# A change to a kernel

A Trainium2 kernel in Tile for eight cores. Each change is traced through the code before it is run; then its result is given, and at the end why.

## The inputs

From the reference program:

~~~python
kernel_name = 'mk_sandwich_d1_jaxref_r8_5de0bf'
~~~

The reference program's inputs, by name, type and shape, before any split over the cores:

~~~text
L0_attn_x: bfloat16 [4, 1024, 128]
L0_attn_ln_g: bfloat16 [128]
L0_attn_ln_b: bfloat16 [128]
L0_attn_wq: bfloat16 [128, 1024]
L0_attn_bq: bfloat16 [1024]
L0_attn_wk: bfloat16 [128, 1024]
L0_attn_bk: bfloat16 [1024]
L0_attn_wv: bfloat16 [128, 1024]
L0_attn_bv: bfloat16 [1024]
L0_attn_w0: bfloat16 [1024, 128]
L0_attn_b0: bfloat16 [128]
L0_ffn_router_w: bfloat16 [8, 128]
L0_ffn_lora_down: bfloat16 [8, 16, 128]
L0_ffn_lora_up: bfloat16 [8, 128, 16]
~~~

## The kernel

This version passes the check below.

~~~python
import concourse.bass as bass
import concourse.tile as tile
from concourse import mybir
from concourse.dve_ops import TENSOR_TENSOR_REDUCE_ADD_MIN
from concourse.kernels.custom_comms.operand import get_peer_info
from concourse.libnrt import PhysicalAddress
from concourse.replica_groups import logical_to_physical_core_id
BF = mybir.dt.bfloat16
F32 = mybir.dt.float32
U32 = mybir.dt.uint32
ALU = mybir.AluOpType
ACT = mybir.ActivationFunctionType
X = mybir.AxisListType.X
ET = mybir.EngineType
GROUPS = [list(range(8))]
EPS = 1e-5
NB = 8
NS = 5
NT = 2
ORDER = (4, 5, 0, 1, 2, 3, 6, 7)
def input_shard_spec():
    return {
        "L0_attn_x": (("core_a", "core_b"), None, None),
        "L0_attn_wq": (None, "hbm"),
        "L0_attn_wk": (None, "hbm"),
        "L0_attn_wv": (None, "hbm"),
        "L0_attn_bq": ("hbm",),
        "L0_attn_bk": ("hbm",),
    }
def _peer(arm, rank):
    phys = logical_to_physical_core_id(arm.logical - arm.logical % 8 + rank, arm.node_id_4)
    info = get_peer_info(arm.pa, PhysicalAddress.from_phys(phys, node_id=arm.node_id_4))
    return info.peer_pid, info.peer_routing_id, info.peer_dma_mask
def _engines_between(arm, src, dst):
    base = arm.logical - arm.logical % 8
    a, b = (PhysicalAddress.from_phys(logical_to_physical_core_id(base + r, arm.node_id_4), node_id=arm.node_id_4)
            for r in (src, dst))
    return bin(get_peer_info(a, b).peer_dma_mask).count("1")
class Clock:
    def __init__(self):
        self.pe = self.dve = self.act = self.pool = 0.0
        self.s = [0.0] * NS
        self.si = 0
        self.tp = [0.0] * NT
        self.ti = 0
        self.o = 0.0
    def misc(self, until):
        self.s[self.si] = until
        self.si = (self.si + 1) % NS
    def on(self, eng, ns, after=0.0):
        t = max(getattr(self, eng), self.pe, after) + ns
        setattr(self, eng, t)
        return t
def kernel(tc, ins, outs):
    nc = tc.nc
    x_d, out_d = ins["L0_attn_x"], outs[0]
    half_v = nc.vector.snap(nc.vector.partition_id() % 2)
    def col(d):
        return d[:].rearrange("(c p) -> p c", p=128)
    import contextlib
    es = contextlib.ExitStack()
    with es:
        cp = es.enter_context(tc.sbuf_pool(name="const", bufs=1))
        wp = es.enter_context(tc.sbuf_pool(name="work", bufs=2))
        jp = es.enter_context(tc.sbuf_pool(name="junkp", bufs=4))
        ptp = es.enter_context(tc.sbuf_pool(name="pt", bufs=6))
        ps_s = es.enter_context(tc.psum_pool(name="ps_s", bufs=NS))
        ps_t = es.enter_context(tc.psum_pool(name="ps_t", bufs=NT))
        ps_o = es.enter_context(tc.psum_pool(name="ps_o", bufs=1))
        snd = [cp.tile([128, 2, 128], BF, name=f"snd{t}") for t in range(4)]
        rcv = [cp.tile([128, 128], BF, name=f"rcv{t}") for t in range(4)]
        gb = [cp.tile([128, 8, 128], BF, name=f"gb{t}") for t in range(4)]
        weffs = cp.tile([128, 128], BF, name="weffs")
        weffr = cp.tile([128, 2, 128], BF, name="weffr")
        x_sb = cp.tile([128, NB, 128], BF, name="x_sb")
        xv = x_d[0].rearrange("(t p) e -> p t e", p=128)
        wq = cp.tile([128, 512], BF, name="wq")
        wk = cp.tile([128, 512], BF, name="wk")
        wv = cp.tile([128, 512], BF, name="wv")
        small = cp.tile([128, 18], BF, name="small")
        w0 = cp.tile([128, 8, 128], BF, name="w0")
        b0b = cp.tile([128, 128], BF, name="b0b")
        x_own = cp.tile([128, 4, 128], BF, name="x_own")
        rw = cp.tile([8, 128], BF, name="rw")
        ld = cp.tile([128, 128], BF, name="ld")
        lu = cp.tile([128, 8, 16], BF, name="lu")
        nc.scalar.preload_act_table_set("natural_log_exp_and_others")
        nc.sync.dma_start(out=x_sb[:, 4:8], in_=xv[:, 4:8])
        nc.sync.dma_start(out=wq[:], in_=ins["L0_attn_wq"][:, :])
        nc.scalar.dma_start(out=small[:, 0:1], in_=col(ins["L0_attn_ln_g"]))
        nc.scalar.dma_start(out=small[:, 1:2], in_=col(ins["L0_attn_ln_b"]))
        nc.sync.dma_start(out=wk[:], in_=ins["L0_attn_wk"][:, :])
        nc.sync.dma_start(out=x_sb[:, 0:4], in_=xv[:, 0:4])
        nc.scalar.dma_start(out=small[:, 2:6], in_=col(ins["L0_attn_bq"]))
        nc.scalar.dma_start(out=small[:, 6:10], in_=col(ins["L0_attn_bk"]))
        nc.sync.dma_start(out=wv[:], in_=ins["L0_attn_wv"][:, :])
        ident = cp.tile([128, 128], BF, name="ident")
        mask = cp.tile([128, 1024], BF, name="mask")
        maskT = cp.tile([128, 128], BF, name="maskT")
        emask = cp.tile([128, 8], F32, name="emask")
        epst = cp.tile([128, 2], F32, name="epst")
        qT = cp.tile([128, 4, 1024], BF, name="qT")
        kT = cp.tile([128, 4, 1024], BF, name="kT")
        qab = cp.tile([128, 8, 1024], BF, name="qab")
        kab = cp.tile([128, 8, 1024], BF, name="kab")
        orow = cp.tile([8, 1024], BF, name="orow")
        va = cp.tile([128, NB, 8, 65], BF, name="va")
        smallf = cp.tile([128, 10], F32, name="smallf")
        nc.vector.memset(mask[:, 512:1024], 0.0)
        nc.vector.memset(ident[:], 0.0)
        nc.vector.memset(epst[:, 0:1], EPS)
        nc.vector.memset(epst[:, 1:2], EPS * EPS)
        mhalf = cp.tile([128, 4], F32, name="mhalf")
        nc.vector.memset(mhalf[:], -0.5)
        nc.vector.memset(mask[:, 0:512], 0.0)
        zrow = cp.tile([8, 1024], BF, name="zrow")
        nc.vector.memset(maskT[:], 0.0)
        nc.vector.memset(qab[64:128, 0:4].rearrange("p c n -> p (c n)").bitcast(U32), 0)
        nc.gpsimd.affine_select(out=ident[:], in_=ident[:], compare_op=ALU.not_equal, fill=1.0,
                                base=0, pattern=[[-1, 128]], channel_multiplier=1)
        nc.gpsimd.affine_select(out=mask[:, 0:128], in_=mask[:, 0:128], compare_op=ALU.is_ge, fill=-1e30,
                                base=0, pattern=[[1, 128]], channel_multiplier=-1)
        nc.gpsimd.affine_select(out=maskT[:], in_=maskT[:], compare_op=ALU.is_ge, fill=-1e30,
                                base=0, pattern=[[-1, 128]], channel_multiplier=1)
        nc.gpsimd.memset(kab[64:128].rearrange("p c n -> p (c n)").bitcast(U32), 0)
        nc.gpsimd.memset(orow[:].bitcast(U32), 0x3F803F80)
        nc.gpsimd.memset(va[:, :, :, 64:65], 1.0)
        nc.gpsimd.memset(emask[:], 1.0)
        nc.gpsimd.affine_select(out=emask[:], in_=emask[:], compare_op=ALU.is_ge, fill=0.0,
                                base=0, pattern=[[-16, 8]], channel_multiplier=1)
        nc.gpsimd.affine_select(out=emask[:], in_=emask[:], compare_op=ALU.is_ge, fill=0.0,
                                base=15, pattern=[[16, 8]], channel_multiplier=-1)
        nc.gpsimd.tensor_copy(out=smallf[:, 0:2], in_=small[:, 0:2])
        nc.gpsimd.tensor_copy(out=smallf[:, 2:10], in_=small[:, 2:10])
        nc.scalar.dma_start(out=kab[64:65], in_=orow[:])
        nc.gpsimd.memset(qab[64:128, 4:8].rearrange("p c n -> p (c n)").bitcast(U32), 0)
        nmbs = [cp.tile([128, 2, 128], BF, name=f"nmb{k}") for k in range(3)]
        for t in nmbs:
            nc.gpsimd.memset(t[:].rearrange("p h c -> p (h c)").bitcast(U32), 0)
        mv = cp.tile([128, NB, 2], F32, name="mv")
        lnv = cp.tile([128, NB], F32, name="lnv")
        rs = cp.tile([128, NB], F32, name="rs")
        zn = cp.tile([128, NB, 128], BF, name="zn")
        xnT = cp.tile([128, NB * 128], BF, name="xnT")
        xhb = cp.tile([128, 4, 128], F32, name="xhb")
        mvo = cp.tile([128, 4, 2], F32, name="mvo")
        xc = cp.tile([128, 4, 128], F32, name="xc")
        own = cp.tile([128, 4, 128], F32, name="own")
        w0o = cp.tile([128, 4, 128], BF, name="w0o")
        weff = cp.tile([128, 128], BF, name="weff")
        rwT = cp.tile([128, 8], BF, name="rwT")
        luT = cp.tile([128, 128], BF, name="luT")
        coll = es.enter_context(tc.collective(replica_groups=GROUPS, sems=9,
                                              shared_outs=[r[:] for r in rcv] + [g[:] for g in gb] + [weffr[:]]))
        es.enter_context(tc.manual_schedule(engines={ET.PE, ET.Activation, ET.DVE}))
        warm = ps_s.tile([128, 512], F32, name="warm", tag="s")
        for _ in range(11):
            nc.tensor.matmul(warm[:], lhsT=mask[:, 512:640], rhs=mask[:, 512:1024], start=True, stop=True)
        def ln_stats(hh):
            ts = range(hh * 4, hh * 4 + 4)
            sts = []
            for t in ts:
                st = wp.tile([128, 6], F32, name="st", bufs=4)
                nc.vector.bn_stats(out=st[:], in_=x_sb[:, t])
                sts.append(st)
            for t, st in zip(ts, sts):
                nc.vector.bn_aggr(out=mv[:, t], in_=st[:])
            tsl = slice(hh * 4, hh * 4 + 4)
            nc.scalar.activation(out=lnv[:, tsl], in_=mv[:, tsl, 1], func=ACT.Ln, bias=epst[:, 1:2], scale=1.0 + EPS)
            nc.scalar.activation(out=rs[:, tsl], in_=lnv[:, tsl], func=ACT.Exp, scale=-0.5)
        def ln_apply(hh):
            pT = ps_s.tile([128, 4, 128], BF, name="pT", tag="s")
            for t in range(hh * 4, hh * 4 + 4):
                nc.vector.tensor_scalar(out=zn[:, t], in0=x_sb[:, t], scalar1=mv[:, t, 0:1], scalar2=rs[:, t:t + 1],
                                        op0=ALU.subtract, op1=ALU.mult)
                nc.tensor.transpose(pT[:, t - hh * 4], zn[:, t], ident[:])
                if hh == 1:
                    nc.tensor.matmul(warm[:, 0:192], lhsT=mask[:, 512:640], rhs=mask[:, 512:704], start=True, stop=True)
            if hh == 1:
                for _ in range(2):
                    nc.tensor.matmul(warm[:], lhsT=mask[:, 512:640], rhs=mask[:, 512:1024], start=True, stop=True)
            nc.scalar.activation(out=xnT[:, hh * 512:(hh + 1) * 512], in_=pT[:].rearrange("p t e -> p (t e)"),
                                 func=ACT.Identity, scale=smallf[:, 0:1], bias=smallf[:, 1:2])
        m = Clock()
        done = {}
        def head(c, hh):
            return c // 2 * 4 + hh * 2 + c % 2
        def less_busy():
            return "act" if m.act <= m.dve + 100 else "dve"
        def copy(out, in_, c_dve, c_act):
            eng = less_busy()
            (nc.scalar.copy if eng == "act" else nc.vector.tensor_copy)(out=out, in_=in_)
            t = m.on(eng, c_act if eng == "act" else c_dve, m.pe + 60)
            m.misc(t)
            return t
        def evac(eng, out, in_, bias):
            if eng == "act":
                nc.scalar.activation(out=out, in_=in_, func=ACT.Identity, bias=bias)
            else:
                nc.vector.tensor_scalar(out=out, in0=in_, scalar1=bias, scalar2=None, op0=ALU.add)
        def proj_qk(c, n):
            sl = slice(n * 512, (n + 1) * 512)
            for w, dst, b in ((wq, qT, 2), (wk, kT, 6)):
                p = ps_s.tile([128, 512], F32, name="pqk", tag="s")
                nc.tensor.matmul(p[:], lhsT=w[:, c * 128:(c + 1) * 128], rhs=xnT[:, sl], start=True, stop=True)
                m.pe = max(m.pe, m.s[m.si]) + 266
                eng = less_busy()
                evac(eng, dst[:, c, sl], p[:], smallf[:, b + c:b + 1 + c])
                m.s[m.si] = m.on(eng, 571 if eng == "act" else 658)
                m.si = (m.si + 1) % NS
            if c % 2:
                cs = slice(c - 1, c + 1)
                for hh in range(2):
                    hd = slice(head(c - 1, hh), head(c - 1, hh) + 2)
                    rows = slice(hh * 64, hh * 64 + 64)
                    nc.sync.dma_start(out=kab[0:64, hd, sl], in_=kT[rows, cs, sl])
                    nc.sync.dma_start(out=qab[0:64, hd, sl], in_=qT[rows, cs, sl])
                done["by head", c // 2, n] = max(m.act, m.dve) + 3500
            done["qk", c, n] = max(m.act, m.dve) + 60
        def proj_v(j):
            p = ps_t.tile([128, 512], F32, name="pv", tag="tp")
            nc.tensor.matmul(p[:], lhsT=xnT[:, j * 128:(j + 1) * 128], rhs=wv[:], start=True, stop=True)
            m.pe = max(m.pe, m.tp[m.ti]) + 266
            eng = less_busy()
            (nc.scalar.copy if eng == "act" else nc.vector.tensor_copy)(
                out=va[:, j, :, 0:64], in_=p[:].rearrange("p (h d) -> p h d", h=8))
            m.tp[m.ti] = m.on(eng, 478 if eng == "act" else 598)
            m.ti = (m.ti + 1) % NT
            done["v", j] = m.tp[m.ti - 1]
        nmb = {}
        nm1 = {}
        left = {}
        fin = []
        fin_done = set()
        ready = {}
        def visit(i, banks):
            w = (NB - i) * 128
            if i not in nmb:
                nmb[i] = nmbs[len(nmb) % 3]
                nm1[i] = wp.tile([128, 2, 4], F32, name="nm1") if w > 512 else None
            m.pe += 110
            segs = []
            for pair in banks:
                sps = [ps_s.tile([128, 512], F32, name="sp", tag="s") for _ in pair]
                m.pe = max(m.pe, m.s[m.si], m.s[(m.si + 1) % NS])
                o = 0
                for k in range(len(pair[0])):
                    for sp, bank in zip(sps, pair):
                        c, hh, s, n = bank[k]
                        rows = slice(hh * 64, hh * 64 + 64)
                        nc.tensor.matmul(sp[:, o:o + n], lhsT=qT[rows, c, i * 128:(i + 1) * 128],
                                         rhs=kT[rows, c, i * 128 + s:i * 128 + s + n], start=True, stop=True)
                        segs.append((sp[:, o:o + n], bank[k]))
                    m.pe += n * 0.513 + 4
                    o += n
                for bank in pair:
                    for (_, _, _, n) in bank:
                        m.on("dve", n * 1.04 + 78, m.pe + 100)
                    m.s[m.si] = m.dve + 80
                    m.si = (m.si + 1) % NS
            m.pe += 110
            for sp, (c, hh, s, n) in segs:
                k = hh * 2 + c % 2
                last = s + n == w
                junk = jp.tile([128, 512], BF, name="junk")
                nc.vector.custom_op(TENSOR_TENSOR_REDUCE_ADD_MIN, out=junk[:, 0:n], in0=sp,
                                    in1=mask[:, s:s + n], s0=3e38 if s == 0 else nm1[i][:, c // 2, k:k + 1], s1=-1.0,
                                    accum_out=(nmb if last else nm1)[i][:, c // 2, k:k + 1])
                if last:
                    left[i, c // 2] = left.get((i, c // 2), 4) - 1
                    if not left[i, c // 2]:
                        fin.append((m.dve + 500, i, c // 2))
        def finish_max(i, hf):
            fin_done.add((i, hf))
            isl = slice(i * 128, (i + 1) * 128)
            pm = ps_s.tile([128, 128], BF, name="pm", tag="s")
            nc.tensor.transpose(pm[:], nmb[i][:, hf], ident[:])
            m.pe += 70
            ready[i, hf] = m.pe + 1e5
            yield m.pe + 150
            nmr = wp.tile([4, 128], BF, name="nmr")
            copy(nmr[:], pm[0:4, :], 131, 158)
            nc.sync.dma_start(out=qab[64:65, 4 * hf:4 * hf + 4, isl], in_=nmr[:])
            ready[i, hf] = m.s[m.si - 1] + 2600
        hT = {}
        ho = {}
        state = {"o": None, "odd": False}
        def st_exp(i, blocks):
            isl = slice(i * 128, (i + 1) * 128)
            in_s = not a_q and state["odd"]
            state["odd"] = not state["odd"]
            tp = (ps_s if in_s else ps_t).tile([128, 4, 128], F32, name="tp", tag="s" if in_s else "tp")
            m.pe = max(m.pe, m.s[m.si] if in_s else m.tp[m.ti])
            for k, (c, hh, j) in enumerate(blocks):
                if j == i:
                    nc.tensor.matmul(tp[:, k], lhsT=ident[:], rhs=maskT[:], start=True, stop=False)
                    m.pe += 69
                nc.tensor.matmul(tp[:, k], lhsT=kab[:, head(c, hh), j * 128:(j + 1) * 128], rhs=qab[:, head(c, hh), isl],
                                 start=j != i, stop=True)
                m.pe += 69
            pt = ptp.tile([128, 4, 128], BF, name="pt")
            nc.scalar.activation(out=pt[:], in_=tp[:], func=ACT.Exp, scale=0.125)
            free = m.on("act", 478, m.pe + 100) + 150
            if in_s:
                m.misc(free)
            else:
                m.tp[m.ti] = free
                m.ti = (m.ti + 1) % NT
            return pt, m.act + 300
        def av(i, blocks, pt):
            for k, (c, hh, j) in enumerate(blocks):
                h = c * 2 + hh
                hx = h % 4
                if hx == 0 and j == i:
                    if a_q:
                        state["o"], state["os"] = ps_o.tile([128, 4, 65], F32, name="op"), None
                        m.pe = max(m.pe, m.o)
                    else:
                        state["o"], state["os"] = ps_s.tile([128, 4, 65], F32, name="op", tag="s"), m.si
                        m.pe = max(m.pe, m.s[m.si])
                        m.misc(m.pe + 3000)
                op = state["o"]
                nc.tensor.matmul(op[:, hx], lhsT=pt[:, k], rhs=va[:, j, h], start=j == i, stop=j == NB - 1)
                m.pe += 36
                if hx == 3 and j == NB - 1:
                    gens.append([norm(i, h // 4, op), 0.0])
                    step(gens[-1])
        def norm(i, g, op):
            if g == 0:
                ho[i] = wp.tile([128, 512], BF, name="ho")
            hov = ho[i][:, g * 256:(g + 1) * 256].rearrange("p (h d) -> p h d", h=4)
            rz = wp.tile([128, 4], F32, name="rz")
            rzb = rz[:].unsqueeze(2).to_broadcast([128, 4, 64])
            if not a_q:
                nc.vector.reciprocal(out=rz[:], in_=op[:, :, 64])
                nc.vector.tensor_tensor(out=hov, in0=op[:, :, 0:64], in1=rzb, op=ALU.mult)
                free = m.on("dve", 530, m.pe + 100)
                if state["os"] is None:
                    m.o = free
                else:
                    m.s[state["os"]] = free
                yield free + 100
            else:
                oe = wp.tile([128, 4, 65], F32, name="oe")
                nc.scalar.copy(out=oe[:], in_=op[:])
                m.o = m.on("act", 268, m.pe + 100) + 80
                yield m.o
                nc.vector.reciprocal(out=rz[:], in_=oe[:, :, 64])
                nc.gpsimd.tensor_tensor(out=hov, in0=oe[:, :, 0:64], in1=rzb, op=ALU.mult)
                m.on("dve", 94)
                yield m.on("pool", 570, m.dve + 100) + 100
            if g == 1:
                last_tail = tail(i)
                if i == ORDER[-1]:
                    state["first"] = True
                yield from last_tail
        gens = []
        def step(g):
            try:
                g[1] = next(g[0])
            except StopIteration:
                gens.remove(g)
        def out_proj(t, bb, po):
            for c in range(4):
                nc.tensor.matmul(po[:, bb], lhsT=hT[t][:, bb, c], rhs=w0o[:, c], start=c == 0, stop=c == 3)
            m.pe += 4 * 69
        def tail(i):
            t = i // 2
            first = t not in hT
            if first:
                hT[t] = wp.tile([128, 2, 4, 128], BF, name="hT")
            last = i == ORDER[-1]
            if last:
                po = ps_s.tile([128, 2, 128], F32, name="po", tag="s")
                out_proj(t, 1 - i % 2, po)
                m.misc(m.pe + 1e4)
            ph = ps_s.tile([128, 4, 128], BF, name="ph", tag="s")
            for c in range(4):
                nc.tensor.transpose(ph[:, c], ho[i][:, c * 128:(c + 1) * 128], ident[:])
            m.pe += 4 * 69
            yield m.pe + 150
            if last:
                nc.vector.tensor_copy(out=hT[t][:, i % 2, 0:2], in_=ph[:, 0:2])
                nc.scalar.copy(out=hT[t][:, i % 2, 2:4], in_=ph[:, 2:4])
                m.on("dve", 200)
                te = m.on("act", 264)
                m.misc(te)
            else:
                te = copy(hT[t][:, i % 2], ph[:], 330, 478)
            if first:
                return
            yield te + 100
            if last:
                out_proj(t, i % 2, po)
            else:
                po = ps_s.tile([128, 2, 128], F32, name="po", tag="s")
                out_proj(t, 0, po)
                out_proj(t, 1, po)
            yield m.pe + 150
            nc.scalar.copy(out=snd[t][:], in_=po[:])
            ms, m.si = m.si, (m.si + 1) % NS
            m.s[ms] = m.on("act", 270, m.pe + 100) + 500
            sent = m.act
            yield m.act + 100
            nc.vector.tensor_tensor(out=own[:, t], in0=po[:, bass.ds(half_v, 1)].rearrange("p o e -> p (o e)"),
                                    in1=xhb[:, t], op=ALU.add)
            m.s[ms] = m.on("dve", 200) + 80
            for arm in tc.SwitchCoreId([ET.Pool], n=128):
                r = arm.logical % 8
                p = _peer(arm, r ^ 1)
                coll.remote_dma(rcv[t][:], snd[t][:, 1 - r % 2], remote_sem=coll.sems[t], pid=p[0], routing_id=p[1],
                                dma_engine_mask=p[2])
            coll.wait_inc(coll.sems[t], 16, acquire=[rcv[t][:]])
            m.on("pool", 500, sent)
            if last:
                state["first"] = False
            yield sent + 2000
            yield from post(t)
        def rsqrt(out, var):
            nc.gpsimd.tensor_scalar(out=out, in0=var, scalar1=EPS, scalar2=None, op0=ALU.add)
            nc.gpsimd.tensor_tensor(out=out, in0=out, in1=mhalf[:, 0:out.shape[1]], op=ALU.pow)
        def sum_sq(in_, name):
            sq = wp.tile([128, 128], BF, name="sq", bufs=4)
            ss = wp.tile([128, 1], F32, name=name, bufs=4)
            nc.scalar.activation(out=sq[:], in_=in_, func=ACT.Square, accum_out=ss[:])
            return ss
        def rstd(ss, bias, name):
            r = wp.tile([128, 1], F32, name=name, bufs=4)
            nc.scalar.activation(out=r[:], in_=ss[:], func=ACT.Ln, bias=bias, scale=1.0 / 128)
            nc.scalar.activation(out=r[:], in_=r[:], func=ACT.Exp, scale=-0.5)
            return r
        def post(t):
            e, en, c_tt = (nc.vector, "dve", 202) if not a_q else (nc.gpsimd, "pool", 381)
            y = wp.tile([128, 128], F32, name="y", bufs=4)
            e.tensor_tensor(out=y[:], in0=own[:, t], in1=rcv[t][:], op=ALU.add)
            yield m.on(en, c_tt) + 100
            r1 = rstd(sum_sq(y[:], "ssy"), epst[:, 0:1], "ry")
            yield m.on("act", 750) + 100
            xb = wp.tile([128, 128], BF, name="xb", bufs=4)
            x1 = wp.tile([128, 128], F32, name="x1", bufs=4)
            nc.vector.scalar_tensor_tensor(out=xb[:], in0=y[:], scalar=r1[:], in1=xc[:, t], op0=ALU.mult, op1=ALU.add)
            nc.vector.scalar_tensor_tensor(out=x1[:], in0=y[:], scalar=r1[:], in1=x_own[:, t], op0=ALU.mult,
                                           op1=ALU.add)
            yield m.on("dve", 420) - 100
            pz = ps_s.tile([128, 128], BF, name="pz", tag="s")
            nc.tensor.transpose(pz[:], xb[:], ident[:])
            m.pe += 70
            ssx = sum_sq(xb[:], "ssx")
            eb = wp.tile([128, 1], F32, name="eb", bufs=4)
            nc.gpsimd.tensor_scalar(out=eb[:], in0=ssx[:], scalar1=EPS / 128, scalar2=EPS * EPS, op0=ALU.mult, op1=ALU.add)
            m.on("act", 200)
            yield m.pe + 150
            xT = wp.tile([128, 128], BF, name="xT", bufs=4)
            yield copy(xT[:], pz[:], 131, 158) + 100
            if t == 0:
                z = wp.tile([128, 128], BF, name="z")
                rz = rstd(ssx, epst[:, 0:1], "rzz")
                nc.gpsimd.tensor_scalar(out=z[:], in0=xb[:], scalar1=rz[:], scalar2=None, op0=ALU.mult)
                m.on("act", 500)
                yield m.on("pool", 500, m.act) + 100
                pz = ps_s.tile([128, 128], BF, name="pz", tag="s")
                nc.tensor.transpose(pz[:], z[:], ident[:])
                m.pe += 70
                yield m.pe + 150
                zT = wp.tile([128, 128], BF, name="zT")
                yield copy(zT[:], pz[:], 131, 158) + 100
                yield from gates(zT)
            while not state.get("weff"):
                yield m.pe + 1000
            pf = ps_s.tile([128, 128], F32, name="pf", tag="s")
            nc.tensor.matmul(pf[:], lhsT=xT[:], rhs=weff[:], start=True, stop=False)
            nc.tensor.matmul(pf[:], lhsT=xT[:], rhs=ident[:], start=False, stop=True)
            m.pe += 140
            yield m.pe + 150
            if a_q or b_q:
                f = wp.tile([128, 128], F32, name="f", bufs=4)
                yield copy(f[:], pf[:], 198, 158) + 100
            else:
                f = pf
                m.misc(m.pe + 2000)
            r3 = rstd(sum_sq(f[:], "ssf"), eb[:], "rf")
            yield m.on("act", 750) + 100
            nc.vector.scalar_tensor_tensor(out=gb[t][:, 0], in0=f[:], scalar=r3[:], in1=x1[:], op0=ALU.mult, op1=ALU.add)
            m.on("dve", 202)
            for arm in tc.SwitchCoreId([ET.Pool], n=128):
                r = arm.logical % 8
                if r == 0:
                    n = sum(_engines_between(arm, s, 0) for s in range(1, 8))
                    coll.wait_inc(coll.sems[4 + t], n, acquire=[gb[t][:, 1:8]])
                else:
                    p = _peer(arm, 0)
                    coll.remote_dma(gb[t][:, r], gb[t][:, 0], remote_sem=coll.sems[4 + t], pid=p[0], routing_id=p[1],
                                    dma_engine_mask=p[2])
            state.setdefault("stored", []).append(t)
        def store(t):
            ov = out_d[:, :, :].rearrange("b (t h p) e -> t h p b e", h=2, p=128)[t]
            for arm in tc.SwitchCoreId([ET.SP], n=128):
                if arm.logical % 8 == 0:
                    for h in range(2):
                        nc.sync.dma_start(out=ov[h], in_=gb[t][:].rearrange("p (b h) e -> h p b e", h=2)[h])
        def prep_late():
            nc.sync.dma_start(out=w0[:], in_=ins["L0_attn_w0"][:, :].rearrange("(c p) e -> p c e", p=128))
            nc.sync.dma_start(out=small[:, 10:18], in_=col(ins["L0_attn_bv"]))
            nc.sync.dma_start(out=b0b[:], in_=ins["L0_attn_b0"][:].partition_broadcast(128))
            half_s = nc.sync.snap(nc.sync.partition_id() % 2)
            nc.sync.dma_start(out=x_own[:], in_=x_d[0].rearrange("(t h p) e -> h p t e", h=2, p=128)[bass.ds(half_s, 1)]
                              .rearrange("o p t e -> (o p) t e"))
            nc.sync.dma_start(out=rw[:], in_=ins["L0_ffn_router_w"][:, :])
            nc.sync.dma_start(out=ld[:], in_=ins["L0_ffn_lora_down"][:, :, :].rearrange("e r h -> (e r) h"))
            nc.sync.dma_start(out=lu[:], in_=ins["L0_ffn_lora_up"][:, :, :].rearrange("e h r -> h e r"))
            yield m.pe + 7000
            bvb = cp.tile([128, 8, 128], BF, name="bvb")
            ro = cp.tile([128, 4], F32, name="ro")
            nc.vector.tensor_copy(out=mvo[:], in_=mv[:].rearrange("p (t h) s -> p t h s", h=2)[:, :, bass.ds(half_v, 1)]
                                  .rearrange("p t o s -> p t (o s)"))
            rsqrt(ro[:], mvo[:, :, 1])
            nc.gpsimd.tensor_copy(out=bvb[:], in_=small[:, 10:18].unsqueeze(2).to_broadcast([128, 8, 128]))
            nc.vector.tensor_copy(out=w0o[:], in_=w0[:, bass.ds(half_v * 4, 4)])
            mw = cp.tile([128, 6], F32, name="mw")
            nc.vector.tensor_reduce(out=mw[:, 0:4], in_=w0o[:], axis=X, op=ALU.add)
            nc.gpsimd.tensor_scalar(out=mw[:, 0:4], in0=mw[:, 0:4], scalar1=1.0 / 128, scalar2=None, op0=ALU.mult)
            nc.gpsimd.tensor_tensor(out=w0o[:], in0=w0o[:], in1=mw[:, 0:4].unsqueeze(2).to_broadcast([128, 4, 128]),
                                    op=ALU.subtract)
            nc.gpsimd.tensor_tensor(out=xc[:], in0=x_own[:], in1=mvo[:, :, 0:1].to_broadcast([128, 4, 128]),
                                    op=ALU.subtract)
            m.on("pool", 5000)
            m.on("dve", 900)
            yield m.pool + 200
            pb = ps_s.tile([128, 128], F32, name="pb", tag="s")
            for c in range(8):
                nc.tensor.matmul(pb[:], lhsT=bvb[:, c], rhs=w0[:, c], start=c == 0, stop=c == 7)
            m.pe += 8 * 69
            yield m.pe + 150
            bias = cp.tile([128, 128], F32, name="bias")
            nc.vector.tensor_tensor(out=bias[:], in0=pb[:], in1=b0b[:], op=ALU.add)
            m.misc(m.on("dve", 202))
            yield m.dve + 100
            nc.vector.tensor_reduce(out=mw[:, 4:5], in_=bias[:], axis=X, op=ALU.add)
            nc.gpsimd.tensor_scalar(out=mw[:, 5:6], in0=mw[:, 4:5], scalar1=-1.0 / 128, scalar2=None, op0=ALU.mult)
            nc.gpsimd.tensor_scalar(out=bias[:], in0=bias[:], scalar1=mw[:, 5:6], scalar2=None, op0=ALU.add)
            for s in (i // 2 for i in ORDER[::2]):
                nc.gpsimd.tensor_scalar(out=xhb[:, s], in0=xc[:, s], scalar1=ro[:, s:s + 1], scalar2=None, op0=ALU.mult)
                nc.gpsimd.tensor_tensor(out=xhb[:, s], in0=xhb[:, s], in1=bias[:], op=ALU.add)
            m.on("dve", 202)
            m.on("pool", 4000, m.dve)
            yield m.pe + 300
            prw = ps_s.tile([128, 136], BF, name="prw", tag="s")
            nc.tensor.transpose(prw[:, 0:8], rw[:], ident[0:8, 0:8])
            nc.tensor.transpose(prw[:, 8:136], lu[:].rearrange("p e r -> p (e r)"), ident[:])
            m.pe += 140
            yield m.pe + 150
            luf = cp.tile([128, 128], F32, name="luf")
            nc.scalar.copy(out=rwT[:], in_=prw[:, 0:8])
            nc.scalar.activation(out=luf[:], in_=prw[:, 8:136], func=ACT.Identity, accum_out=mw[:, 4:5])
            m.misc(m.on("act", 300))
            nc.gpsimd.tensor_scalar(out=mw[:, 5:6], in0=mw[:, 4:5], scalar1=-1.0 / 128, scalar2=None, op0=ALU.mult)
            nc.gpsimd.tensor_scalar(out=luT[:], in0=luf[:], scalar1=mw[:, 5:6], scalar2=None, op0=ALU.add)
        def gates(zT0):
            z0b = cp.tile([128, 128], BF, name="z0b")
            nc.gpsimd.tensor_copy(out=z0b[:], in_=zT0[:, 0:1].to_broadcast([128, 128]))
            yield m.on("pool", 200) + 100
            plg = ps_s.tile([128, 8], F32, name="plg", tag="s")
            nc.tensor.matmul(plg[:], lhsT=z0b[:], rhs=rwT[:], start=True, stop=True)
            lg = cp.tile([128, 8], F32, name="lg")
            nc.vector.tensor_copy(out=lg[:], in_=plg[:])
            top = cp.tile([128, 8], F32, name="top")
            nc.vector.max(out=top[:], in_=lg[:])
            neg = cp.tile([128, 1], F32, name="neg")
            nc.gpsimd.tensor_scalar(out=neg[:], in0=top[:, 0:1], scalar1=-1.0, scalar2=None, op0=ALU.mult)
            sel = cp.tile([128, 8], F32, name="sel")
            nc.gpsimd.tensor_scalar(out=sel[:], in0=lg[:], scalar1=top[:, 1:2], scalar2=None, op0=ALU.is_ge)
            m.on("dve", 350, m.pe + 100)
            yield m.on("pool", 300, m.dve) + 100
            ex = cp.tile([128, 8], F32, name="ex")
            nc.scalar.activation(out=ex[:], in_=lg[:], func=ACT.Exp, bias=neg[:])
            yield m.on("act", 193) + 100
            nc.gpsimd.tensor_tensor(out=ex[:], in0=ex[:], in1=sel[:], op=ALU.mult)
            em = cp.tile([128, 8], F32, name="em")
            nc.gpsimd.tensor_tensor(out=em[:], in0=ex[:], in1=emask[:], op=ALU.mult)
            yield m.on("pool", 400) + 100
            zs = cp.tile([128, 3], F32, name="zs")
            nc.vector.tensor_reduce(out=zs[:, 0:1], in_=ex[:], axis=X, op=ALU.add)
            nc.vector.tensor_reduce(out=zs[:, 1:2], in_=em[:], axis=X, op=ALU.add)
            nc.vector.reciprocal(out=zs[:, 2:3], in_=zs[:, 0:1])
            yield m.on("dve", 400) + 100
            ldg = cp.tile([128, 128], BF, name="ldg")
            nc.gpsimd.tensor_scalar(out=ldg[:], in0=ld[:], scalar1=zs[:, 1:2], scalar2=zs[:, 2:3], op0=ALU.mult,
                                    op1=ALU.mult)
            yield m.on("pool", 763) + 100
            pw = ps_s.tile([128, 128], F32, name="pw", tag="s")
            nc.tensor.matmul(pw[:], lhsT=ldg[:], rhs=luT[:], start=True, stop=True)
            nc.vector.tensor_copy(out=weffs[:], in_=pw[:])
            nc.gpsimd.tensor_copy(out=weffr[:, 0], in_=weffs[:])
            for arm in tc.SwitchCoreId([ET.Pool], n=128):
                p = _peer(arm, (arm.logical % 8) ^ 1)
                coll.remote_dma(weffr[:, 1], weffs[:], remote_sem=coll.sems[8], pid=p[0], routing_id=p[1],
                                dma_engine_mask=p[2])
            coll.wait_inc(coll.sems[8], 16, acquire=[weffr[:, 1]])
            yield m.on("pool", 700, m.dve) + 3000
            nc.vector.tensor_copy(out=weff[:], in_=weffr[:, bass.ds(half_v, 1)].rearrange("p o e -> p (o e)"))
            state["weff"] = True
            yield m.on("dve", 200) + 100
        def a_visits(i):
            w = (NB - i) * 128
            if w > 768:
                return [[[[(c, hh, s, min(512, w - s))] for hh in range(2)] for s in range(0, w, 512)] for c in range(4)]
            vis = [[[[(c, hh, 0, min(512, w))] for hh in range(2)] for c in cs] for cs in ((0, 1), (2, 3))] if w > 256 else []
            if w > 512 or w <= 256:
                s = 512 if w > 512 else 0
                per = 512 // (w - s)
                vis.append([[[(c, hh, s, w - s) for c in range(c0, min(4, c0 + per))] for hh in range(2)]
                            for c0 in range(0, 4, per)])
            return vis
        a_q = [(i, v) for i in ORDER[1:] for v in a_visits(i)]
        a_q = [(ORDER[0], [pair]) for v in a_visits(ORDER[0]) for pair in v] + a_q
        b_q = []
        for i in ORDER:
            blocks = [(c, hh, j) for c in range(4) for hh in range(2) for j in range(i, NB)]
            b_q += [(i, blocks[k:k + 4]) for k in range(0, len(blocks), 4)]
        c_q = [("qk", c, 1) for c in range(4)] + [("ln",)] + [("qk", c, 0) for c in range(4)]
        c_q += [("v", j) for j in range(7, -1, -1)]
        av_q = []
        def a_start():
            i, v = a_q[0]
            need = {("qk", sg[0], n) for pair in v for bk in pair for sg in bk for n in {0 if i < 4 else 1, 1}}
            if not need <= done.keys():
                return None
            return max([m.pe, m.s[m.si], m.s[(m.si + 1) % NS], m.s[(m.si + 2 * len(v) - 1) % NS] - 380]
                       + [done[k] for k in need])
        def b_start():
            i, blocks = b_q[0]
            hf = max(c for (c, _, _) in blocks) // 2
            if (i, hf) not in fin_done or len(av_q) >= 4:
                return None
            need = {("by head", c // 2, 0 if i < 4 else 1) for (c, _, _) in blocks}
            return max([m.pe, m.tp[m.ti] if a_q else min(m.tp[m.ti], m.s[m.si]), ready[i, hf]] + [done[k] for k in need])
        ln_stats(1)
        ln_apply(1)
        ln_stats(0)
        m.act = m.pe = m.dve = m.pool = 8000.0
        while a_q or b_q or c_q or av_q or fin:
            assert m.pe < 1e6
            for f in list(fin):
                if f[0] <= m.pe:
                    fin.remove(f)
                    gens.append([finish_max(f[1], f[2]), 0.0])
                    step(gens[-1])
            for g in sorted(gens, key=lambda g: g[1]):
                if g[1] <= m.pe:
                    step(g)
            while not a_q and state.get("stored"):
                store(state["stored"].pop(0))
            cand = []
            if av_q and all(("v", j) in done for (_, _, j) in av_q[0][2]):
                cand.append((max(m.pe, av_q[0][0]), 0, "v"))
            if a_q and (t := a_start()) is not None:
                cand.append((t, -2 if m.dve - m.pe < 700 else 3, "a"))
            if b_q and (t := b_start()) is not None:
                cand.append((t, -1 if m.act - m.pe < 800 else 2 if m.act - m.pe < 1400 else 4, "b"))
            urgent = a_q and a_start() is None or av_q and any(("v", j) not in done for (_, _, j) in av_q[0][2])
            if c_q:
                cand.append((max(m.pe, m.s[m.si], min(m.act, m.dve) - 600), -3 if urgent else 1.5, "c"))
            wait = [f[0] for f in fin] + [g[1] for g in gens]
            if not cand:
                m.pe = max(m.pe, min(wait))
                continue
            t, _, k = min(cand, key=lambda q: (max(q[0], m.pe + 60), q[1]))
            if wait and min(wait) < t:
                m.pe = max(m.pe, min(wait))
                continue
            if k == "a":
                i, v = a_q.pop(0)
                visit(i, v)
            elif k == "b":
                i, blocks = b_q.pop(0)
                m.pe = max(m.pe, t)
                pt, at = st_exp(i, blocks)
                av_q.append((at, i, blocks, pt))
            elif k == "v":
                at, i, blocks, pt = av_q.pop(0)
                m.pe = max(m.pe, at)
                av(i, blocks, pt)
            else:
                it = c_q.pop(0)
                if it[0] == "ln":
                    ln_apply(0)
                    t = m.on("dve", 900)
                    m.on("act", 670, t + 300)
                    m.s[m.si] = m.act
                    m.si = (m.si + 1) % NS
                    late = prep_late()
                    gens.append([late, next(late)])
                else:
                    (proj_qk if it[0] == "qk" else proj_v)(*it[1:])
        while gens:
            g = gens[-1] if state.get("first") else min(gens, key=lambda g: g[1])
            m.pe = max(m.pe, g[1])
            step(g)
            while state.get("stored"):
                store(state["stored"].pop(0))
~~~

## The check

Each version is built for the chip and then run in the instruction-level simulator with its race detector on. The run must end, and the outputs must be finite and agree with the reference within bounds. A version can fail by a data race, a semaphore race, a deadlock, NaN or inf, wrong values, a read of memory that it has not written, or a refusal by the build. The simulator fills memory that was never written with NaN and refuses most reads of bytes that still belong to an earlier tile. Tile gives a tile its slot at its first write; tiles of one tag take their slots in the order in which the code first writes them, while other ready work may be reordered; a deadlock over slots is found when the kernel is built.

## Change 1, to the kernel above

~~~diff
--- before.py
+++ after.py
@@ -17,7 +17,7 @@
 NB = 8
 NS = 5
 NT = 2
-ORDER = (4, 5, 0, 1, 2, 3, 6, 7)
+ORDER = (4, 0, 1, 5, 2, 3, 6, 7)
 def input_shard_spec():
     return {
         "L0_attn_x": (("core_a", "core_b"), None, None),
@@ -323,7 +323,7 @@
                 nc.tensor.matmul(op[:, hx], lhsT=pt[:, k], rhs=va[:, j, h], start=j == i, stop=j == NB - 1)
                 m.pe += 36
                 if hx == 3 and j == NB - 1:
-                    gens.append([norm(i, h // 4, op), 0.0])
+                    gens.append([norm(i, h // 4, op), 0.0, i // 2 == ORDER[-1] // 2])
                     step(gens[-1])
         def norm(i, g, op):
             if g == 0:
@@ -350,11 +350,10 @@
                 m.on("dve", 94)
                 yield m.on("pool", 570, m.dve + 100) + 100
             if g == 1:
-                last_tail = tail(i)
-                if i == ORDER[-1]:
-                    state["first"] = True
-                yield from last_tail
+                yield from tail(i)
         gens = []
+        def open_gens():
+            return gens if b_q or state.get("sent") else [g for g in gens if g[2]]
         def step(g):
             try:
                 g[1] = next(g[0])
@@ -413,20 +412,28 @@
             coll.wait_inc(coll.sems[t], 16, acquire=[rcv[t][:]])
             m.on("pool", 500, sent)
             if last:
-                state["first"] = False
+                state["sent"] = True
             yield sent + 2000
             yield from post(t)
         def rsqrt(out, var):
             nc.gpsimd.tensor_scalar(out=out, in0=var, scalar1=EPS, scalar2=None, op0=ALU.add)
             nc.gpsimd.tensor_tensor(out=out, in0=out, in1=mhalf[:, 0:out.shape[1]], op=ALU.pow)
         def sum_sq(in_, name):
+            if not a_q:
+                sq = wp.tile([128, 128], BF, name="sqv", bufs=4)
+                ss = wp.tile([128, 1], F32, name=name, bufs=4)
+                nc.vector.scalar_tensor_tensor(out=sq[:], in0=in_, scalar=1.0 / 128, in1=in_, op0=ALU.mult, op1=ALU.mult,
+                                               accum_out=ss[:])
+                m.on("dve", 330)
+                return ss
             sq = wp.tile([128, 128], BF, name="sq", bufs=4)
             ss = wp.tile([128, 1], F32, name=name, bufs=4)
-            nc.scalar.activation(out=sq[:], in_=in_, func=ACT.Square, accum_out=ss[:])
+            nc.scalar.activation(out=sq[:], in_=in_, func=ACT.Square, scale=128 ** -0.5, accum_out=ss[:])
+            m.on("act", 300)
             return ss
         def rstd(ss, bias, name):
             r = wp.tile([128, 1], F32, name=name, bufs=4)
-            nc.scalar.activation(out=r[:], in_=ss[:], func=ACT.Ln, bias=bias, scale=1.0 / 128)
+            nc.scalar.activation(out=r[:], in_=ss[:], func=ACT.Ln, bias=bias)
             nc.scalar.activation(out=r[:], in_=r[:], func=ACT.Exp, scale=-0.5)
             return r
         def post(t):
@@ -434,8 +441,10 @@
             y = wp.tile([128, 128], F32, name="y", bufs=4)
             e.tensor_tensor(out=y[:], in0=own[:, t], in1=rcv[t][:], op=ALU.add)
             yield m.on(en, c_tt) + 100
-            r1 = rstd(sum_sq(y[:], "ssy"), epst[:, 0:1], "ry")
-            yield m.on("act", 750) + 100
+            ss = sum_sq(y[:], "ssy")
+            yield max(m.act, m.dve) + 60
+            r1 = rstd(ss, epst[:, 0:1], "ry")
+            yield m.on("act", 450) + 100
             xb = wp.tile([128, 128], BF, name="xb", bufs=4)
             x1 = wp.tile([128, 128], F32, name="x1", bufs=4)
             nc.vector.scalar_tensor_tensor(out=xb[:], in0=y[:], scalar=r1[:], in1=xc[:, t], op0=ALU.mult, op1=ALU.add)
@@ -447,8 +456,7 @@
             m.pe += 70
             ssx = sum_sq(xb[:], "ssx")
             eb = wp.tile([128, 1], F32, name="eb", bufs=4)
-            nc.gpsimd.tensor_scalar(out=eb[:], in0=ssx[:], scalar1=EPS / 128, scalar2=EPS * EPS, op0=ALU.mult, op1=ALU.add)
-            m.on("act", 200)
+            nc.gpsimd.tensor_scalar(out=eb[:], in0=ssx[:], scalar1=EPS, scalar2=EPS * EPS, op0=ALU.mult, op1=ALU.add)
             yield m.pe + 150
             xT = wp.tile([128, 128], BF, name="xT", bufs=4)
             yield copy(xT[:], pz[:], 131, 158) + 100
@@ -478,8 +486,10 @@
             else:
                 f = pf
                 m.misc(m.pe + 2000)
-            r3 = rstd(sum_sq(f[:], "ssf"), eb[:], "rf")
-            yield m.on("act", 750) + 100
+            ss = sum_sq(f[:], "ssf")
+            yield max(m.act, m.dve) + 60
+            r3 = rstd(ss, eb[:], "rf")
+            yield m.on("act", 450) + 100
             nc.vector.scalar_tensor_tensor(out=gb[t][:, 0], in0=f[:], scalar=r3[:], in1=x1[:], op0=ALU.mult, op1=ALU.add)
             m.on("dve", 202)
             for arm in tc.SwitchCoreId([ET.Pool], n=128):
@@ -643,13 +653,11 @@
             for f in list(fin):
                 if f[0] <= m.pe:
                     fin.remove(f)
-                    gens.append([finish_max(f[1], f[2]), 0.0])
+                    gens.append([finish_max(f[1], f[2]), 0.0, True])
                     step(gens[-1])
-            for g in sorted(gens, key=lambda g: g[1]):
+            for g in sorted(open_gens(), key=lambda g: g[1]):
                 if g[1] <= m.pe:
                     step(g)
-            while not a_q and state.get("stored"):
-                store(state["stored"].pop(0))
             cand = []
             if av_q and all(("v", j) in done for (_, _, j) in av_q[0][2]):
                 cand.append((max(m.pe, av_q[0][0]), 0, "v"))
@@ -660,7 +668,7 @@
             urgent = a_q and a_start() is None or av_q and any(("v", j) not in done for (_, _, j) in av_q[0][2])
             if c_q:
                 cand.append((max(m.pe, m.s[m.si], min(m.act, m.dve) - 600), -3 if urgent else 1.5, "c"))
-            wait = [f[0] for f in fin] + [g[1] for g in gens]
+            wait = [f[0] for f in fin] + [g[1] for g in open_gens()]
             if not cand:
                 m.pe = max(m.pe, min(wait))
                 continue
@@ -689,12 +697,12 @@
                     m.s[m.si] = m.act
                     m.si = (m.si + 1) % NS
                     late = prep_late()
-                    gens.append([late, next(late)])
+                    gens.append([late, next(late), True])
                 else:
                     (proj_qk if it[0] == "qk" else proj_v)(*it[1:])
         while gens:
-            g = gens[-1] if state.get("first") else min(gens, key=lambda g: g[1])
+            g = min(open_gens(), key=lambda g: g[1])
             m.pe = max(m.pe, g[1])
             step(g)
-            while state.get("stored"):
+            while state.get("sent") and state.get("stored"):
                 store(state["stored"].pop(0))
~~~

### Trace

1. The hunks in order.
 - `ORDER` becomes (4, 0, 1, 5, 2, 3, 6, 7); it feeds `a_q`, `b_q`, the `nmbs` rotation, `hT`, `ho` and `ORDER[::2]`.
 - Generator entries gain a third field; the entries from `av` carry `i // 2 == ORDER[-1] // 2`.
 - `state["first"]` goes; `open_gens()` filters by `b_q`, `state["sent"]` and `g[2]`.
 - `sum_sq` gains a VectorE branch when `a_q` is empty: tag `sqv`, `scalar_tensor_tensor` with `accum_out`. The 1/128 moves from `rstd` into `sum_sq`.
 - `post` gains yields between `sum_sq` and `rstd`; the `eb` constant changes.
 - The main loop loses its stores; the last loop stores only after `sent`.

2. `ORDER[::2]` is now (4, 1, 2, 6), so `s` runs 2, 0, 1, 3. All four slices of `xhb` are still written in `prep_late`. That closes.

3. Could `nmbs` be reused before `finish_max` has read it? The rotation gives 4→0, 0→1, 1→2, 5→0, 2→1, 3→2, 6→0, 7→1. Between 4 and 5 lie all visits of 0 and 1; between 5 and 6 lie 2 and 3; between 2 and 7 lie 3 and 6. `fin` becomes due at `m.dve + 500`, and the main loop empties due entries before each visit. Two row blocks lie between a write and its reuse, as they did before, so no overwrite shows. `nm1` is still taken only by 0, 1, 2, 3, in that order.

4. Does row block 0, moved forward, read something not yet written? `a_start` needs `("qk", c, 0)`, `b_start` needs `("by head", c // 2, 0)`, and the `av` candidate needs every `("v", j)`. While the next visit lacks a `("qk", c, 0)` or the next `av` lacks a `("v", j)`, `urgent` drives `c_q`. Those tests close it. `w0o`, `xhb`, `rwT` and `luT` come from `prep_late`, modelled at roughly 13 µs after `ln`. The first pair to complete is now t = 0, after 8 + 16 + 14 = 38 quads at about 478 ns each, while the first pair used to complete after 14 quads. The margin grows.

5. `hT` has two slots and the order of first writes is 2, 0, 1, 3. `hT[2]` stays live from `tail(4)` to `tail(5)`, beside `hT[0]`. Before `tail(2)` writes `hT[1]`, the 6 quads of block 5 and 12 of block 2 have passed since block 1 ended, so `out_proj` of t = 0 is in the stream. `hT[3]` needs both `hT[2]` and `hT[0]` released; both are complete long before block 6. A suspended t = 1 generator holds one slot only.

6. Can `open_gens` suspend `norm(3, 1)` before its transposes, so that `ho[7]` waits on a read placed later? `b_start` requires `len(av_q) < 4`, so when the last quad leaves `b_q` at most four quads are queued: two of block 6 and two of block 7. The av work of block 3 and two quads of block 6 are already out, about 956 ns of ACT pace after block 3 ended. `norm(3, 1)` wakes near `m.pe + 730` without a DVE backlog. Its four transposes from `ho[3]` should precede `ho[7]`; this rests on the modelled pace.

7. PSUM tag `s` has NS = 5. Frozen generators can be those of t = 0, 2 and 1, each holding at most one of `ph`, `po`, `pz`, `pf`. The last tail holds `po` and `ph`. That totals 3 + 2 = 5, and the `op` and `tp` tiles are read in the step that writes them. No cycle appears.

8. `tail(7)` calls `out_proj(3, 0, po)` first, which needs the copy made by `tail(6)`. `norm(7, 0)` and `norm(7, 1)` each add 530 to `m.dve` after `norm(6, 1)`, so the wake of 7 is about 1060 later. `tail(6)` needs 276 + 150. Both carry `True`, so the copy comes first.

9. Can `min(open_gens(), ...)` meet an empty list? The main loop ends after the last av, which appends `norm(7, 1)` with `True`; it stays open until `state["sent"] = True`, after which all are open. The wait for `weff` in post(3) comes after `sent`, so post(0) can then run `gates`. Stores held back by `sent` are drained in later turns, since post(3) is stepped after it and appends its own entry. Closed.

10. Scaling. ACT: (x·128^-0.5)² sums to the mean square. VectorE: (x/128)·x sums to the same. `rstd` drops the factor. `eb` was ss·EPS/128 + EPS² and is now mean·EPS + EPS². The algebra agrees. `sqv` costs 4 × 256 bytes, a small growth.

11. Operands of the new VectorE branch: `scalar_tensor_tensor(out=sq[:], in0=in_, scalar=1.0 / 128, in1=in_, ...)`. For `y[:]` and `xb[:]` both tensor inputs are one SBUF tile starting at partition 0, which is legal. What is `in_` at the third call, `sum_sq(f[:], "ssf")`?

12. In `post`, `if a_q or b_q:` copies `pf` into an SBUF `f`; otherwise `f = pf`, a tile of `ps_s` in PSUM. The branch in `sum_sq` is `if not a_q:`. With both queues empty, `in0` and `in1` are therefore both `pf[:]` in PSUM. The Trainium skill (PSUM page) allows a VectorE instruction at most one tensor input from PSUM; given two, trn2 reads the second as zeros and reports no error. Being the same tile twice is not among its exceptions, which are pointer scalars and the match pairs.

13. Is this reached? post(3) follows `tail(7)`, whose norm exists only after the last `av`, with `a_q` and `b_q` empty. It is reached on every schedule for t = 3, and for other t whose `pf` step runs late. The old line was a ScalarE Square with a single input. The later `scalar_tensor_tensor` into `gb[t]` has `f` in PSUM and `x1` in SBUF, one PSUM input, so it stays legal.

14. If the instruction ran as the skill describes, `ss` would be 0 and `r3` would be eb^-0.5. With a mean square near 1, `eb` is near 1e-5 and `r3` near 316, far from the true value: finite and wrong. If operands are checked when the kernel is built, it stops there first. The printed lines do not show such a check.

15. Weighing. The order, slots, generators and scaling hold as traced; step 6 is the softest of them. The certain fault is the double PSUM input in `sum_sq(f[:], "ssf")`, present whatever the schedule. It is an operand combination that the hardware rules do not allow, so refusal by the build is the leading forecast. Wrong values in block t = 3 is the close second if nothing refuses it.

Verdict before the run: the build refuses it (chance of passing: 9 in 100).

### Result

The version was refused by the build.

~~~text
AssertionError: scalar_tensor_tensor: in0 and in1 cannot both be in PSUM; an instruction reads at most one non-scalar input from PSUM (copy one to SBUF first)
~~~

## Trying a fix

Steps 11 to 13 found this: the assertion's in0 and in1 are both `in_` in the new `scalar_tensor_tensor`, and for `ssf` that is `pf` once `a_q` and `b_q` are empty. That square must read PSUM once; ScalarE does so without another copy.

~~~diff
--- before.py
+++ after.py
@@ -420,5 +420,5 @@
             nc.gpsimd.tensor_tensor(out=out, in0=out, in1=mhalf[:, 0:out.shape[1]], op=ALU.pow)
         def sum_sq(in_, name):
-            if not a_q:
+            if not a_q and (b_q or name != "ssf"):
                 sq = wp.tile([128, 128], BF, name="sqv", bufs=4)
                 ss = wp.tile([128, 1], F32, name=name, bufs=4)
~~~

When `f = pf` was taken, `b_q` was already empty and stays so, hence `ssf` goes to the Square with one input and the same 1/128 scaling. `ssy` and `ssx` keep VectorE, reading SBUF tiles. No new tag or slot appears. The refusal may have hidden a deadlock over slots, since suspended generators could hold `ho` or tag `s` tiles; the count of 3 + 2 against `NS` of 5 has no spare. Chance of passing: 79 in 100.

The patched version passed the check.

The run confirms the cause; the patched version was not run on a chip. The patch cures the fault: no VectorE square takes `pf` twice. It gives up VectorE for `ssf` there, and also for an SBUF `f` copied while `b_q` was filled, should `b_q` empty before `sum_sq`. No slot deadlock arose in this version's order. The run shows that it is accepted, not that every placement of the suspended generators would be.

## Why change 1 failed

The deciding rule is that a VectorE instruction may take at most one tensor input from PSUM. The build enforces it, and the Trainium skill's PSUM page states it; its exceptions, pointer scalars and the match pairs, do not cover one tile named twice.

Before the change, `nc.scalar.activation(... func=ACT.Square ...)` protected these lines, because it has one tensor input.

On a chip. The build refuses this version, so no program exists and nothing reaches a chip.

The trace in hindsight. The forecast was right, by the right cause. Steps 12 and 13 decided it, and they hold.

Step 7 is false in "the `op` and `tp` tiles are read in the step that writes them". An `op` is filled over 8 - i calls of `av`: two calls per group in block 6, and one only in block 7. It is read after the last of them, so it can hold a slot across steps.

Step 14 left open whether the build checks these operands, and the message settles that it does. Step 6 rested on the modelled pace. The patched version keeps the same order and generators and passed, so no deadlock arose there from steps 5 to 7.

To carry over. When a one-input ScalarE reduction becomes a two-input VectorE instruction with the same tensor as `in0` and `in1`, check at each call site, and in each branch that sets the argument, whether that tensor can be a PSUM tile.
